# Rescheduling of the per-tile trips on the sync, gpsimd, tensor and vector engines: statistics, maxima, norm scales, projection and shift order in the attention and FFN pipeline

A Trainium2 kernel in raw Bass, reviewed for correctness before it was run.

## The reference

~~~python
import numpy as np
import jax
import jax.numpy as jnp
def _softmax(x, axis=-1):
    return jax.nn.softmax(x, axis=axis)
def _gelu(x):
    return jax.nn.gelu(x, approximate=True)
def _silu(x):
    return jax.nn.silu(x)
def _sigmoid(x):
    return jax.nn.sigmoid(x)
def _layernorm(x, axis=-1, eps=1e-05):
    m = jnp.mean(x, axis=axis, keepdims=True)
    v = jnp.var(x, axis=axis, keepdims=True)
    return (x - m) / jnp.sqrt(v + eps)
def _scatter_add(tgt, idx, src, axis=0):
    return tgt.at[idx].add(src)
def _segment_sum(src, seg, n):
    return jax.ops.segment_sum(src, seg, n)
kernel_name = 'mk_xattn_ffn_d1_seqx_r8_f4d3d4'
def setup_inputs(seed: int=0):
    np.random.seed(seed)
    _w = jnp.asarray
    def _rec_inputs():
        import jax
        import jax.numpy as jnp
        _rk = jax.random.key(seed)
        x = -0.0002928 + 1 * jax.random.normal(jax.random.fold_in(_rk, 1), (64, 64, 256), jnp.float32)
        _lenS = 64 - jax.random.randint(jax.random.fold_in(_rk, 7), (64,), 0, max(1, 64 // 4) + 1, jnp.int32)
        _lenS2 = 64 - jax.random.randint(jax.random.fold_in(_rk, 8), (64,), 0, max(1, 64 // 4) + 1, jnp.int32)
        _ctx_512P = jax.random.normal(jax.random.fold_in(_rk, 11), (64, 16, 64), jnp.float32)
        _ctx_512c = jax.random.dirichlet(jax.random.fold_in(_rk, 511), 0.3 * jnp.ones((16,), jnp.float32), (64, 64))
        _ctx_512t = jnp.einsum('bsk,bkd->bsd', _ctx_512c, _ctx_512P)
        _ctx_512t = _ctx_512t * jax.lax.rsqrt(jnp.mean(jnp.square(_ctx_512t)) + 1e-12) * 0.953939
        ctx_512 = 0.000227908 + 0.99994 * (_ctx_512t + 0.3 * jax.random.normal(jax.random.fold_in(_rk, 611), (64, 64, 64), jnp.float32))
        return (x, ctx_512)
    x, ctx_512 = _rec_inputs()
    def _L0_xattn_setup():
        import jax, jax.numpy as jnp
        import numpy as np
        B, S, L = (2, 128, 128)
        DIM_Q, H, K, D_C, D_CQ, R = (256, 16, 128, 64, 192, 64)
        def _rope_tables(seq_len, dim, dtype):
            inv_freq = 1.0 / 10000.0 ** (jnp.arange(0, dim, 2, dtype=dtype) / dim)
            t = jnp.arange(seq_len, dtype=dtype)
            freqs = t[:, None] * inv_freq[None, :]
            sin = jnp.repeat(jnp.sin(freqs), 2, axis=-1)
            cos = jnp.repeat(jnp.cos(freqs), 2, axis=-1)
            return (sin, cos)
        def _rotate_half(x):
            h = x.shape[-1] // 2
            return jnp.concatenate([-x[..., h:], x[..., :h]], axis=-1)
        key = jax.random.key(seed)
        ks = jax.random.split(key, 8)
        s_in = 1.0 / np.sqrt(DIM_Q)
        s_k = 1.0 / np.sqrt(K)
        s_cq = 1.0 / np.sqrt(D_CQ)
        s_c = 1.0 / np.sqrt(D_C)
        return {'hidden_q': jax.random.normal(ks[0], (B, S, DIM_Q), jnp.float32), 'kv_c': jax.random.normal(ks[1], (B, L, D_C), jnp.float32), 'Wq': jax.random.normal(ks[2], (H * K, DIM_Q), jnp.float32) * s_in, 'w_kc_q': jax.random.normal(ks[3], (H, K, D_CQ), jnp.float32) * s_k, 'w_kc_kv': jax.random.normal(ks[4], (H, K, D_C), jnp.float32) * s_k, 'W_qr': jax.random.normal(ks[5], (H, D_CQ, R), jnp.float32) * s_cq / np.sqrt(R), 'W_kr': jax.random.normal(ks[6], (H, D_C, R), jnp.float32) * s_c, 'Wo': jax.random.normal(ks[7], (DIM_Q, H * K), jnp.float32) * s_k}
    _L0_xattn_all = _L0_xattn_setup()
    _L0_xattn_in = {k: v for k, v in _L0_xattn_all.items() if k in ('Wq', 'w_kc_q', 'w_kc_kv', 'W_qr', 'W_kr', 'Wo')}
    del _L0_xattn_all
    def _L0_ffn_setup():
        import jax, jax.numpy as jnp
        import numpy as np
        EPS_NORM = 1e-12
        EPS_Q = 1e-05
        def simple_rmsnorm(x):
            d = x.shape[-1]
            n = jnp.maximum(jnp.linalg.norm(x, axis=-1, keepdims=True), EPS_NORM)
            return x / n * jnp.sqrt(jnp.asarray(d, x.dtype))
        def activation_quant(x):
            scale = 127.0 / jnp.clip(jnp.max(jnp.abs(x), axis=-1, keepdims=True), EPS_Q, None)
            return jnp.clip(jnp.round(x * scale), -128.0, 127.0) / scale
        def weight_quant(w):
            scale = 1.0 / jnp.clip(jnp.mean(jnp.abs(w)), EPS_Q, None)
            return jnp.clip(jnp.round(w * scale), -1.0, 1.0) / scale
        def bitlinear158(x, w):
            xn = simple_rmsnorm(x)
            xq = xn + jax.lax.stop_gradient(activation_quant(xn) - xn)
            wq = w + jax.lax.stop_gradient(weight_quant(w) - w)
            return jnp.einsum('bsd,od->bso', xq, wq)
        key = jax.random.key(seed)
        k1, k2, k3 = jax.random.split(key, 3)
        dim, inner = (256, 1024)
        x = jax.random.normal(k1, (4, 256, dim), dtype=jnp.float32)
        w1 = jax.random.normal(k2, (inner, dim), dtype=jnp.float32) * 0.02
        w2 = jax.random.normal(k3, (dim, inner), dtype=jnp.float32) * 0.02
        return {'x': x, 'w1': w1, 'w2': w2}
    _L0_ffn_all = _L0_ffn_setup()
    _L0_ffn_in = {k: v for k, v in _L0_ffn_all.items() if k in ('w1', 'w2')}
    del _L0_ffn_all
    return {'x': x, 'ctx_512': ctx_512, 'L0_xattn_Wq': _L0_xattn_in['Wq'], 'L0_xattn_w_kc_q': _L0_xattn_in['w_kc_q'], 'L0_xattn_w_kc_kv': _L0_xattn_in['w_kc_kv'], 'L0_xattn_W_qr': _L0_xattn_in['W_qr'], 'L0_xattn_W_kr': _L0_xattn_in['W_kr'], 'L0_xattn_Wo': _L0_xattn_in['Wo'], 'L0_ffn_w1': _L0_ffn_in['w1'], 'L0_ffn_w2': _L0_ffn_in['w2']}
def reference(x, ctx_512, L0_xattn_Wq, L0_xattn_w_kc_q, L0_xattn_w_kc_kv, L0_xattn_W_qr, L0_xattn_W_kr, L0_xattn_Wo, L0_ffn_w1, L0_ffn_w2):
    import jax
    import jax.numpy as jnp
    def _L0_xattn_ref(hidden_q, kv_c, Wq, w_kc_q, w_kc_kv, W_qr, W_kr, Wo):
        import jax, jax.numpy as jnp
        import numpy as np
        B, S, L = (2, 128, 128)
        DIM_Q, H, K, D_C, D_CQ, R = (256, 16, 128, 64, 192, 64)
        def _rope_tables(seq_len, dim, dtype):
            inv_freq = 1.0 / 10000.0 ** (jnp.arange(0, dim, 2, dtype=dtype) / dim)
            t = jnp.arange(seq_len, dtype=dtype)
            freqs = t[:, None] * inv_freq[None, :]
            sin = jnp.repeat(jnp.sin(freqs), 2, axis=-1)
            cos = jnp.repeat(jnp.cos(freqs), 2, axis=-1)
            return (sin, cos)
        def _rotate_half(x):
            h = x.shape[-1] // 2
            return jnp.concatenate([-x[..., h:], x[..., :h]], axis=-1)
        b, s, _ = hidden_q.shape
        l = kv_c.shape[1]
        q_hk = (hidden_q @ Wq.T).reshape(b, s, H, K)
        q_big = jnp.einsum('bshk,hkq->bshq', q_hk, w_kc_q)
        sin, cos = _rope_tables(l, D_C, kv_c.dtype)
        kv_rope = kv_c * cos[None] + _rotate_half(kv_c) * sin[None]
        q_r = jnp.einsum('bshq,hqr->bhsr', q_big, W_qr)
        k_r = jnp.einsum('bld,hdr->bhlr', kv_rope, W_kr)
        scores = jnp.einsum('bhsr,bhlr->bhsl', q_r, k_r)
        attn = jax.nn.softmax(scores, axis=-1)
        ctx_c = jnp.einsum('bhsl,bld->bhsd', attn, kv_rope)
        ctx_lat = jnp.einsum('bhsd,hkd->bshk', ctx_c, w_kc_kv)
        out = ctx_lat.reshape(b, s, H * K) @ Wo.T
        return out
    def _L0_ffn_ref(x, w1, w2):
        import jax, jax.numpy as jnp
        import numpy as np
        EPS_NORM = 1e-12
        EPS_Q = 1e-05
        def simple_rmsnorm(x):
            d = x.shape[-1]
            n = jnp.maximum(jnp.linalg.norm(x, axis=-1, keepdims=True), EPS_NORM)
            return x / n * jnp.sqrt(jnp.asarray(d, x.dtype))
        def activation_quant(x):
            scale = 127.0 / jnp.clip(jnp.max(jnp.abs(x), axis=-1, keepdims=True), EPS_Q, None)
            return jnp.clip(jnp.round(x * scale), -128.0, 127.0) / scale
        def weight_quant(w):
            scale = 1.0 / jnp.clip(jnp.mean(jnp.abs(w)), EPS_Q, None)
            return jnp.clip(jnp.round(w * scale), -1.0, 1.0) / scale
        def bitlinear158(x, w):
            xn = simple_rmsnorm(x)
            xq = xn + jax.lax.stop_gradient(activation_quant(xn) - xn)
            wq = w + jax.lax.stop_gradient(weight_quant(w) - w)
            return jnp.einsum('bsd,od->bso', xq, wq)
        h = bitlinear158(x, w1)
        h = jax.nn.gelu(h, approximate=False)
        return bitlinear158(h, w2)
    x = x + _L0_xattn_ref(_layernorm(x, axis=-1), ctx_512, L0_xattn_Wq, L0_xattn_w_kc_q, L0_xattn_w_kc_kv, L0_xattn_W_qr, L0_xattn_W_kr, L0_xattn_Wo)
    x = x + _L0_ffn_ref(_layernorm(x, axis=-1), L0_ffn_w1, L0_ffn_w2)
    return x
_drawn_inputs = setup_inputs
def setup_inputs(seed=0):
    import zlib
    import numpy as np
    out = dict(_drawn_inputs(seed))
    spreads = {}
    factors = {}
    for name, (base, spread) in spreads.items():
        noise = np.random.default_rng([zlib.crc32(name.encode()), seed]).standard_normal(out[name].shape)
        drawn = base * np.exp(spread * noise) if base else spread * noise
        out[name] = jnp.asarray(drawn.astype(out[name].dtype))
    for name, factor in factors.items():
        out[name] = (out[name] * factor).astype(out[name].dtype)
    return out
~~~

## The kernel before

This version passed the check below.

Parts that the change does not touch are left out, as marked.

~~~python
from contextlib import ExitStack
import numpy as np
import concourse.bass as bass
from concourse import mybir
F32 = mybir.dt.float32
F32R = mybir.dt.float32r
BF16 = mybir.dt.bfloat16
I32 = mybir.dt.int32
ALU = mybir.AluOpType
ACT = mybir.ActivationFunctionType
AX = mybir.AxisListType
P = 128
B, S, D = 64, 64, 256
L, DC = 64, 64
H, K = 16, 128
DCQ, R = 192, 64
F = 1024
HP = H // 2
KC = D // P
FC = F // P
NT = B * S // P
BB = 4
NB = B // BB
TB = BB * S
SLOTS = HP * 2
MAGIC = 1.5 * 2.0 ** 23
EPS_LN = 1e-5
EPS_Q = 1e-5
EPS_N = 1e-12
GT = 4
NG = NT // GT
GR = 4
GB = 4
NEWTON = 3
RSQRT_OPS = 3 * NEWTON + 2
RSTD_STEPS = 4
PART = 8
WARM = 16
KR = 8
YR = 4
LAST = NT + 10
NORM_STEPS = RSQRT_OPS + 3
def build(nc, x, kv, wq, wk_t, wqr, wkr_t, wkv, wo_t, w1_t, w2_t, consts, out):
    with ExitStack() as ctx:
# ... lines 45 to 119 left out
        d_s = sb("d_s", [P, 2, HP, DC], F32, at)
        kv_s = sb("kv_s", [P, NT, DC], F32, at)
        at_s = sb("at_s", [P, HP, D], F32, [late - 2 * 2 * 512 * 4])
        em_s = sb("em_s", [P, 2, P], F32, [ffn - 2 * D * 4 - KC * P * 4])
# ... lines 124 to 134 left out
        ps = [ctx.enter_context(nc.psum_tensor(f"ps{i}", [P, 512], F32)) for i in range(4)]
        hps = [ctx.enter_context(nc.psum_tensor(f"hps{i}", [P, 1024], F32)) for i in range(2)]
        bank = [ps[0][:, :], ps[1][:, :], ps[2][:, :], ps[3][:, :],
                hps[0][:, 0:512], hps[0][:, 512:1024], hps[1][:, 0:512], hps[1][:, 512:1024]]
        QB, CB, SB, T, O = bank[0:2], bank[2:4], bank[4:6], bank[6], bank[7]
        rinv_d = nc.dram_tensor("rinv_d", [2, 2, 2, 512], F32, kind="Internal").ap()
# ... lines 141 to 147 left out
        names += """x_normed xt_made xt_hi xt_lo queries q_copied scores quad_maxima red_turned row_maxima shifted exp_done
            quad_sums rinv_steps contexts ctx_divided ctx_hi ctx_lo projected residuals x_centred x_squared x_maxima""".split()
        names += """x_scale_steps x_scaled x_rounded hidden gelu_done g_squared g_maxima
            g_scale_steps norm_steps g_scaled g_rounded products outputs kvt_turned kvt_copied""".split()
        sem = {n: ctx.enter_context(nc.semaphore(n)) for n in names}
        def at_least(e, s, value):
            if value > 0:
                e.wait_ge(s, value)
        def rsqrt(e, v, y, t, done, n):
# ... lines 157 to 161 left out
            step(e.tensor_scalar(t.bitcast(I32), v.bitcast(I32), 1, None, ALU.arith_shift_right))
            step(e.tensor_scalar(y.bitcast(I32), t.bitcast(I32), -1.0, float(0x5F3759DF), ALU.mult, ALU.add))
            for _ in range(NEWTON):
                step(e.scalar_tensor_tensor(out=t, in0=y, scalar=-0.5, in1=y, op0=ALU.mult, op1=ALU.mult))
                step(e.scalar_tensor_tensor(out=t, in0=t, scalar=1.0, in1=v, op0=ALU.mult, op1=ALU.mult))
                step(e.scalar_tensor_tensor(out=y, in0=t, scalar=1.5, in1=y, op0=ALU.add, op1=ALU.mult))
            return n
        def statistics(dve, first, last):
            for t in range(first, last + 1):
                if t < last:
                    if t >= 4:
                        dve.wait_ge(sem["bn_means"], t - 3)
                    if t % 4 == 0:
                        dve.wait_ge(sem[f"x_loaded{t // 4}"], 16)
                    dve.bn_stats(st6[:, t % 4, :], xs[:, t, :]).then_inc(sem["bn_stats"], 1)
                if t > first:
                    dve.wait_ge(sem["bn_stats"], t)
                    dve.bn_aggr(mv[:, t - 1, :], st6[:, (t - 1) % 4, :]).then_inc(sem["bn_means"], 1)
        def reciprocal_deviations(pool, part):
            c = slice(4 * part, 4 * part + 4)
            n = part * RSTD_STEPS
            pool.wait_ge(sem["bn_means"], 4 * part + 4)
            pool.tensor_scalar(nw[0][:, c], mv[:, c, 1], EPS_LN, 1.0, ALU.add, ALU.mult).then_inc(sem["rstd_steps"], 1)
            pool.tensor_scalar(nw[1][:, c], mv[:, c, 0], -1.0, 0.0, ALU.mult, ALU.add).then_inc(sem["rstd_steps"], 1)
            pool.wait_ge(sem["rstd_steps"], n + 1)
            pool.tensor_tensor(rstd[:, c], nw[0][:, c], mhalf[:, :], ALU.pow).then_inc(sem["rstd_steps"], 1)
            pool.wait_ge(sem["rstd_steps"], n + 3)
            pool.tensor_tensor(nmean[:, c], nw[1][:, c], rstd[:, c], ALU.mult).then_inc(sem["rstd_steps"], 1)
        hd = DC // 2
        def rope(e, part, done):
            n, c, r = max(part - 1, 0) * 3, slice(PART * part, PART * part + PART), rot[:, (0, 1, 2, 1)[part], :, :]
            if part == 3:
                e.wait_ge(sem["rope_done"], 1)
            def wide(t):
                return t.unsqueeze(1).to_broadcast([P, PART, t.shape[-1]])
            e.tensor_tensor(kvn[:, c, :], kv_s[:, c, :], wide(turn[:, 0:DC]), ALU.mult).then_inc(done, 1)
            e.tensor_tensor(r[:, :, 0:hd], kv_s[:, c, hd:DC], wide(turn[:, DC:DC + hd]), ALU.mult).then_inc(done, 1)
            e.tensor_tensor(r[:, :, hd:DC], kv_s[:, c, 0:hd], wide(turn[:, DC + hd:2 * DC]), ALU.mult).then_inc(done, 1)
            e.wait_ge(done, n + 3)
            return e.tensor_tensor(kvn[:, c, :], kvn[:, c, :], r, ALU.add)
        FLOOR1 = EPS_Q * EPS_N * EPS_LN ** 0.5 / D ** 0.5 * D
        FLOOR2 = EPS_Q * EPS_N / F ** 0.5
        def tile(t):
            return 0 <= t < NT
        def turns(n):
            return range(4 * ((n + 2) // 4), 4 * ((n + 2) // 4) + 4) if n % 4 == 2 and n + 2 < NT else ()
        FOLD = [CB[0], CB[1], O, O]
        USES = [("k", 0), ("e",), ("x", 0), ("a", 0), ("a", 1), ("q", 0, 0), ("q", 0, 1), ("x", 1), ("q", 0, 2), ("q", 0, 3)]
        for n in range(LAST):
            k, b = n // 2 + 1, 2 * (n % 2)
            if n % 2 == 0 and tile(n - 7):
                USES += [("h", n - 7, 0), ("h", n - 7, 1)]
            if k < NB:
                USES.append(("q", k, b))
            if n % 2 and k + 1 < NB:
                USES.append(("x", k + 1))
            if k < NB:
                USES.append(("q", k, b + 1))
            if turns(n):
                USES.append(("k", (n + 2) // 4))
            if n % 2 and tile(n - 7):
                USES += [("h", n - 7, 0), ("h", n - 7, 1)]
        def hscale(a, t):
            return a[:, t // 2, t % 2:t % 2 + 1]
        def gscale(a, t):
            return a[:, t // 2 + 2, 2 + t % 2:3 + t % 2]
        def turn_bank(*use):
# ... lines 229 to 245 left out
        FB, DB, AT = bank[2:4], bank[4:6], [bank[6], bank[7], bank[2], bank[3]]
# ... lines 247 to 252 left out
        def norm_x(pool, t):
            at_least(pool, sem["xt_made"], t // 2)
            if t % 4 == 0:
                pool.wait_ge(sem["rstd_steps"], (t // 4 + 1) * RSTD_STEPS)
            pool.tensor_scalar(xn[:, t % 2, :], xs[:, t, :], rstd[:, t:t + 1], nmean[:, t:t + 1], ALU.mult, ALU.add).then_inc(sem["x_normed"], 1)
        def x_hi(act, k):
            act.wait_ge(sem["xt_made"], k + 1)
# ... lines 260 to 272 left out
        with nc.Block() as block:
            @block.sync
            def _(sp):
                def shift_rows(u):
                    p = u % 2
                    sp.wait_ge(sem["row_maxima"], u + 1)
                    at_least(sp, sem["shifted"], 2 * (u - 1))
                    for gg in range(2):
                        sp.dma_start(shift[BB * gg:BB * gg + 2, p, :].bitcast(F32).rearrange("b (k s) -> b k s", s=32),
                                     nmax[:, p, 32 * gg:32 * gg + 32].bitcast(F32)).then_inc(sem[f"shift_rows{p}"], 16)
                def rinv_rows(u):
                    p = u % 2
# ... lines 285 to 307 left out
                def factors(hh):
                    hs = slice(hh * HP, hh * HP + HP)
                    sp.dma_start(wqr_a[:, hs, :], wqr[0:P, hs, :]).then_inc(sem[f"qr_k_loaded{hh}"], 16)
                    sp.dma_start(wk_a[:, hs, :], wk_t[0:P, hs, :]).then_inc(sem[f"qr_k_loaded{hh}"], 16)
                def query_weights(hh):
                    hs = slice(hh * HP, hh * HP + HP)
                    sp.dma_start(wq_s[:, hs, :], wq[:, hs, :]).then_inc(sem[f"wq_loaded{hh}"], 16)
                def load_x(part):
                    c = slice(4 * part, 4 * part + 4)
                    sp.dma_start(xs[:, c, :], x[:, c, :]).then_inc(sem[f"x_loaded{part}"], 16)
                def swap_kv(part):
                    c = slice(PART * part, PART * part + PART)
                    sp.dma_start(kvs[0:DC, c, :], kvn[DC:P, c, :]).then_inc(sem["kv_swapped"], 16)
                    sp.dma_start(kvs[DC:P, c, :], kvn[0:DC, c, :]).then_inc(sem["kv_swapped"], 16)
# ... lines 322 to 326 left out
                factors(1)
                load_x(0)
                query_weights(0)
                query_weights(1)
                sp.dma_start(em_s[:, :, :].rearrange("p b c -> p (b c)"), consts[:, 2 * DC:2 * DC + 2 * P]).then_inc(sem["em_loaded"], 16)
                load_x(1)
                sp.wait_ge(sem["t_made"], 2)
                sp.dma_start(w1_s[:, :, :], w1_t.rearrange("(a p) n -> p a n", p=P)).then_inc(sem["w1_loaded"], 16)
                sp.wait_ge(sem["first_turned"], 1)
                swap_kv(0)
                sp.dma_start(kv_s[:, PART:NT, :], kv[:, PART:NT, :]).then_inc(sem["kv_rest_loaded"], 16)
                for n in range(LAST + 1):
                    if n % 2 == 0 and tile(n - 6):
                        turn_x(n - 6)
                        turn_x(n - 5)
                    if n % 2 and tile(n - 10):
                        turn_g(n - 10)
                    if tile(n):
                        shift_rows(n)
                    if n == 0:
                        sp.dma_start(w2_s[:, :, :], w2_t.rearrange("(a p) n -> p a n", p=P)).then_inc(sem["w2_loaded"], 16)
                    if 1 <= n < 7:
                        load_x(n + 1)
                    if n in (3, 4, 5):
                        sp.wait_ge(sem["rope_done"], n - 2)
                        swap_kv(n - 2)
                    if n % 2 and tile(n - 9):
                        turn_g(n - 9)
                    if tile(n - 1):
                        rinv_rows(n - 1)
                        rinv_spread(n - 1)
                    if tile(n - 11):
                        store(n - 11)
                sp.wait_ge(sem["out_stored0"], 16 * (NT // 2))
                sp.wait_ge(sem["out_stored1"], 16 * (NT // 2))
            @block.gpsimd
            def _(pool):
# ... lines 364 to 368 left out
                def centre(t):
                    pool.wait_ge(sem["residuals"], t + 1)
                    if t == 0:
                        pool.wait_ge(sem["rope_done"], 3)
                    at_least(pool, sem["x_squared"], t - YR + 1)
                    at_least(pool, sem["x_maxima"], t - YR + 1)
                    at_least(pool, sem["x_scaled"], t - YR + 1)
                    pool.tensor_scalar(yc[:, t % YR, :], xs[:, t, :], -float(D), xsum[:, t:t + 1], ALU.mult, ALU.add).then_inc(sem["x_centred"], 1)
                def x_round(t):
                    pool.wait_ge(sem["x_scale_steps"], 2 * (t // 2 + 1))
                    at_least(pool, sem["x_rounded"], t)
                    pool.tensor_scalar(xa[:, :], yc[:, t % YR, :], c1[:, t:t + 1], MAGIC, ALU.mult, ALU.add).then_inc(sem["x_scaled"], 1)
                    pool.wait_ge(sem["x_scaled"], t + 1)
                    at_least(pool, sem[f"xqt_turned{t % 2}"], 16 * (t // 2))
                    pool.tensor_scalar(xq[:, t % 2, :], xa[:, :], 1.0, -MAGIC, ALU.mult, ALU.add).then_inc(sem["x_rounded"], 1)
                def g_round(t):
                    pool.wait_ge(sem["g_scale_steps"], 2 * (t // 2 + 1))
                    at_least(pool, sem["g_rounded"], t)
                    pool.tensor_scalar(tq[:, :], g[:, t % GB, :], c2[:, t:t + 1], MAGIC, ALU.mult, ALU.add).then_inc(sem["g_scaled"], 1)
                    pool.wait_ge(sem["g_scaled"], t + 1)
                    at_least(pool, sem[f"gqt_turned{t % 2}"], 16 * (t // 2))
                    pool.tensor_scalar(qb[:, t % 2, :], tq[:, :], 1.0, -MAGIC, ALU.mult, ALU.add).then_inc(sem["g_rounded"], 1)
                def ternary_1():
                    pool.wait_ge(sem["w_rounded"], 2)
                    for c in range(KC):
                        pool.tensor_scalar(w1q[:, c, :], w1_s[:, c, :], 1.0, -MAGIC, ALU.mult, ALU.add).then_inc(sem["w_ternary"], 1)
                def ternary_2(step):
                    for c in range(2):
                        w = w2_s[:, 4 * c:4 * c + 4, :]
                        if step == 0:
                            pool.wait_ge(sem["w_mean_steps"], 8)
                            pool.tensor_scalar(w, w, wscale[:, 1:2], 1.0, ALU.mult, ALU.min).then_inc(sem["w2_rounded"], 1)
                        else:
                            pool.wait_ge(sem["w2_rounded"], 2 * step - 1 + c)
                        if step == 1:
                            pool.tensor_scalar(w, w, -1.0, MAGIC, ALU.max, ALU.add).then_inc(sem["w2_rounded"], 1)
                        if step == 2:
                            pool.tensor_scalar(w2q[:, 4 * c:4 * c + 4, :], w, 1.0, -MAGIC, ALU.mult, ALU.add).then_inc(sem["w_ternary"], 1)
                pool.memset(ones[:, :], 1.0).then_inc(sem["const_set"], 1)
                pool.memset(mhalf[:, :], -0.5).then_inc(sem["eps_set"], 1)
                pool.memset(kvn[:, NT - 1, :], 0.0).then_inc(sem["const_set"], 1)
                for k, w in ((0, D), (1, F)):
                    pool.memset(least[:, 2 * k:2 * k + 2], EPS_N ** 2 * (EPS_LN * D ** 2 if k == 0 else 1.0) / w).then_inc(sem["eps_set"], 1)
                pool.memset(level[:, 0:2], -1.0 / 127.0).then_inc(sem["eps_set"], 1)
                pool.memset(level[:, 2:4], 1.0 / 127.0).then_inc(sem["eps_set"], 1)
                pool.memset(shift[:, :, :].bitcast(F32), 0.0).then_inc(sem["const_set"], 1)
                pool.memset(red[:, :, :], 1.0).then_inc(sem["const_set"], 1)
                pool.wait_ge(sem["eps_set"], 1)
                reciprocal_deviations(pool, 0)
                for t in range(4):
                    norm_x(pool, t)
                reciprocal_deviations(pool, 1)
                pool.wait_ge(sem["turn_loaded"], 16)
                pool.wait_ge(sem["kv_rest_loaded"], 16)
                rope(pool, 1, sem["rope_steps"]).then_inc(sem["rope_done"], 1)
                for n in range(LAST):
                    if n in (0, 1):
                        pool.wait_ge(sem["end_made"], 1)
                        rope(pool, n + 2, sem["rope_steps"]).then_inc(sem["rope_done"], 1)
                    if n % 2 == 0 and 4 <= n < 16:
                        reciprocal_deviations(pool, n // 2)
                    if n % 2 == 0 and tile(n - 6):
                        x_round(n - 6)
                        x_round(n - 5)
                    if n % 2 and tile(n - 9):
                        g_round(n - 9)
                    if tile(n - 2):
                        ctx_lo(n - 2, 0)
                        ctx_lo(n - 2, 1)
                    if tile(n - 3):
                        centre(n - 3)
                    if n % 2 == 0 and tile(n + 4):
                        norm_x(pool, n + 4)
                        norm_x(pool, n + 5)
                    if n % 2 == 0 and tile(n - 9):
                        g_round(n - 9)
                    if n == 2:
                        ternary_1()
                    if 3 <= n < 6:
                        ternary_2(n - 3)
            @block.scalar
            def _(act):
                def q_out(k, b):
                    act.wait_ge(sem["queries"], 4 * k + b + 1)
                    at_least(act, sem["scores"], 2 * (k - 1))
                    act.activation(qf[:, k % 2, 2 * b:2 * b + 2, :], turn_bank("q", k, b).rearrange("p (h t) -> p h t", t=TB), ACT.Copy).then_inc(sem["q_copied"], 1)
                def kvt_out(m):
# ... lines 456 to 472 left out
                def gelu(t, half):
                    act.wait_ge(sem["hidden"], 2 * t + half + 1)
                    if half == 0:
                        act.wait_ge(sem["norm_steps"], NORM_STEPS * (t // 2 + 1))
                        at_least(act, sem["g_scaled"], t - GB + 1)
                        at_least(act, sem["g_maxima"], t - GB + 1)
                        at_least(act, sem["g_squared"], t - GB + 1)
                    act.activation(g[:, t % GB, 512 * half:512 * half + 512], turn_bank("h", t, half), ACT.Gelu, scale=hscale(scl, t)).then_inc(sem["gelu_done"], 1)
                def square_g(t):
                    act.wait_ge(sem["gelu_done"], 2 * t + 2)
                    at_least(act, sem["g_squared"], t)
                    act.wait_ge(sem["x_squared"], min(t + 5, NT))
                    act.activation(sqj[:, :], g[:, t % GB, :], ACT.Square, scale=float(F) ** -0.5, accum_out=gscale(stat, t)).then_inc(sem["g_squared"], 1)
                def w_sum(k, part):
                    w = (w1_s[:, part // 2, 512 * (part % 2):512 * (part % 2) + 512], w2_s[:, 2 * part:2 * part + 2, :].rearrange("p a n -> p (a n)"))[k]
# ... lines 488 to 575 left out
            def _(pe):
# ... lines 577 to 596 left out
                def scores(u):
# ... lines 598 to 609 left out
                    m.then_inc(sem["scores"], 1)
                def turned(u):
                    if u < NT:
                        pe.wait_ge(sem["quad_maxima"], 2 * u + 2)
# ... lines 614 to 627 left out
                def shifts(u):
                    pe.wait_ge(sem[f"shift_rows{u % 2}"], 32 * (u // 2 + 1))
                    if u == 0:
                        pe.wait_ge(sem["em_set"], 1)
                    for b in range(2):
                        pe.matmul(SB[b], em[:, b, :], shift[:, u % 2, :], start=False, stop=True, skip_group_check=True).then_inc(sem["shifted"], 1)
                def contexts(u):
# ... lines 635 to 642 left out
                    m.then_inc(sem["contexts"], 1)
                def project(u, half):
                    if half == 0:
                        pe.wait_ge(sem["ctx_lo"], 2 * u + 2)
# ... lines 647 to 672 left out
                def down(t):
                    pe.wait_ge(sem[f"gqt_turned{t % 2}"], 16 * (t // 2 + 1))
                    pe.wait_ge(sem["residuals"], min(t + 8, NT))
                    if t == 0:
                        pe.wait_ge(sem["w_ternary"], 4)
# ... lines 678 to 695 left out
                def second_fold(hh):
# ... lines 697 to 699 left out
                    for j in range(4):
                        for e in range(2):
                            half, o = slice(R * e, R * e + R), 256 * hh + j * DC
                            m = pe.matmul(DB[e][:, o:o + DC], t_s[half, 4 * hh + j, :], wkr_s[half, 8 * hh + 2 * j + e, :],
                                          start=True, stop=True, skip_group_check=True)
# ... lines 705 to 725 left out
                def end_t():
                    free_bank(pe, "e")
                    pe.wait_ge(sem["const_set"], 2)
                    pe.transpose(turn_bank("e")[:, 0:P], kvn[:, NT - 1:NT + 1, :].rearrange("p j d -> p (j d)"), ident[:, :]).then_inc(sem["end_made"], 1)
                pe.wait_ge(sem["const_set"], 1)
                idle(O, WARM)
# ... lines 732 to 746 left out
                third_fold(1)
                queries(0, 0)
                turn_a(2)
                turn_a(3)
                queries(0, 1)
                x_t(pe, 1)
                queries(0, 2)
                queries(0, 3)
                for n in range(LAST):
                    k, b = n // 2 + 1, 2 * (n % 2)
                    if tile(n):
                        scores(n)
                    if n % 2 == 0 and tile(n - 7):
                        up(n - 7, 0)
                        up(n - 7, 1)
                    if k < NB:
                        queries(k, b)
                    if n % 2 and k + 1 < NB:
                        x_t(pe, k + 1)
                    if n == 3:
                        pe.wait_ge(sem["b_lo_done"], HP // 2)
                    if tile(n - 3):
                        project(n - 3, 0)
                    if n <= NT:
                        turned(n)
                    if tile(n - 3):
                        project(n - 3, 1)
                    if 0 < n < 3:
                        fold_out(n + 1)
                    if k < NB:
                        queries(k, b + 1)
                    if n % 2 and tile(n - 7):
                        up(n - 7, 0)
                    if n == 0:
                        idle(CB[0], 8)
                    if n in (0, 2):
                        w_total(n // 2)
                    if tile(n):
                        shifts(n)
                    if n == 0:
                        pe.wait_ge(sem["wkv_loaded"], 16)
# ... lines 788 to 796 left out
                    if tile(n - 10):
                        down(n - 10)
                    if n % 2 and tile(n - 7):
                        up(n - 7, 1)
            @block.vector
            def _(dve):
                def quadrant_max(u, b):
                    if b == 0:
                        dve.wait_ge(sem["scores"], u + 1)
                        if u == 0:
                            dve.wait_ge(sem["const_set"], 4)
                    dve.tensor_reduce(red[:, u % 2, 16 * b:16 * b + 16], SB[b].rearrange("p (k s) -> p k s", s=32), AX.X, ALU.max,
                                      apply_transpose=True).then_inc(sem["quad_maxima"], 1)
                def quadrant_sum(u, b):
# ... lines 811 to 815 left out
                def row_max(u):
                    dve.wait_ge(sem["red_turned"], u + 1)
                    at_least(dve, sem[f"shift_rows{u % 2}"], 32 * (u // 2))
                    dve.tensor_reduce(nmax[:, u % 2, :].rearrange("p (g s) -> p g s", s=32),
                                      T[0:32, 0:P].rearrange("p (g a s) -> p g s a", g=2, a=2), AX.X, ALU.max, negate=True).then_inc(sem["row_maxima"], 1)
                def row_sum(u):
                    hi = slice(64, 96)
                    dve.wait_ge(sem["red_turned"], u + 2)
                    dve.tensor_reduce(rs[hi, u % 2, :].rearrange("p (g s) -> p g s", s=32),
# ... lines 825 to 828 left out
                def divide(u, b):
# ... lines 830 to 833 left out
                    dve.tensor_tensor(cr[:, :, b * S:(b + 1) * S], CB[b].rearrange("p (h s) -> p h s", s=S),
                                      rb[:, b, :].rearrange("p (h s) -> p h s", s=S), ALU.mult).then_inc(sem["ctx_divided"], 1)
                def residual(t):
                    dve.wait_ge(sem["projected"], t + 1)
                    dve.scalar_tensor_tensor(out=xs[:, t, :], in0=O[:, 0:D], scalar=1.0, in1=xs[:, t, :], op0=ALU.mult, op1=ALU.add,
                                             accum_out=xsum[:, t:t + 1]).then_inc(sem["residuals"], 1)
                def x_max(t):
                    dve.wait_ge(sem["x_centred"], t + 1)
                    dve.tensor_reduce(hscale(amax, t), yc[:, t % YR, :], AX.X, ALU.max, apply_absolute_value=True).then_inc(sem["x_maxima"], 1)
                def x_scale(p):
                    c = slice(2 * p, 2 * p + 2)
                    dve.wait_ge(sem["x_maxima"], 2 * p + 2)
                    dve.scalar_tensor_tensor(out=gm[:, c], in0=amax[:, p, 0:2], scalar=FLOOR1, in1=level[:, 0:2], op0=ALU.max, op1=ALU.mult).then_inc(sem["x_scale_steps"], 1)
                    dve.wait_ge(sem["x_scale_steps"], 2 * p + 1)
                    dve.reciprocal(c1[:, c], gm[:, c]).then_inc(sem["x_scale_steps"], 1)
                def g_max(t):
                    dve.wait_ge(sem["gelu_done"], 2 * t + 2)
                    dve.tensor_reduce(gscale(amax, t), g[:, t % GB, :], AX.X, ALU.max, apply_absolute_value=True).then_inc(sem["g_maxima"], 1)
                def g_scale(p):
                    c = slice(2 * p, 2 * p + 2)
                    dve.wait_ge(sem["g_maxima"], 2 * p + 2)
                    dve.scalar_tensor_tensor(out=gm[:, c], in0=amax[:, p + 2, 2:4], scalar=FLOOR2, in1=level[:, 2:4], op0=ALU.max, op1=ALU.mult).then_inc(sem["g_scale_steps"], 1)
                    dve.wait_ge(sem["g_scale_steps"], 2 * p + 1)
                    dve.reciprocal(c2[:, c], gm[:, c]).then_inc(sem["g_scale_steps"], 1)
                def norms(j):
                    c = slice(2 if j >= NB else 0, 2 if j < 2 else 4)
                    v, r, t, m, s = fw[0][:, c], fw[1][:, c], fw[2][:, c], amax[:, j, c], scl[:, j, c]
                    done, n = sem["norm_steps"], NORM_STEPS * j
                    if j < NB:
                        dve.wait_ge(sem["x_squared"], 2 * j + 2)
                        dve.wait_ge(sem["x_maxima"], 2 * j + 2)
                    if j >= 2:
                        dve.wait_ge(sem["g_squared"], 2 * j - 2)
                        dve.wait_ge(sem["g_maxima"], 2 * j - 2)
                    at_least(dve, done, n)
                    dve.scalar_tensor_tensor(out=v, in0=stat[:, j, c], scalar=1.0, in1=least[:, c], op0=ALU.mult, op1=ALU.max).then_inc(done, 1)
                    dve.wait_ge(done, n + 1)
                    rsqrt(dve, v, r, t, done, n + 1)
                    dve.scalar_tensor_tensor(out=t, in0=r, scalar=1.0, in1=m, op0=ALU.mult, op1=ALU.mult).then_inc(done, 1)
                    dve.wait_ge(done, n + NORM_STEPS - 1)
                    dve.scalar_tensor_tensor(out=s, in0=t, scalar=EPS_Q, in1=wfactor[:, c], op0=ALU.max, op1=ALU.mult).then_inc(done, 1)
                def finish(t):
                    dve.wait_ge(sem["products"], t + 1)
                    dve.wait_ge(sem["norm_steps"], NORM_STEPS * (t // 2 + 3))
                    at_least(dve, sem[f"out_stored{t % 2}"], 16 * (t // 2))
                    dve.scalar_tensor_tensor(out=yo[:, t % 2, :], in0=O[:, D:2 * D], scalar=gscale(scl, t),
                                             in1=xs[:, t, :], op0=ALU.mult, op1=ALU.add).then_inc(sem["outputs"], 1)
                def w_means(k):
                    c = slice(k, k + 1)
                    dve.wait_ge(sem["w_totals"], k + 1)
                    dve.tensor_reduce(wtotal[:, c], T[:, 2 * P + 4 * k:2 * P + 4 * k + 4], AX.X, ALU.add).then_inc(sem["w_mean_steps"], 1)
                    dve.wait_ge(sem["w_mean_steps"], 4 * k + 1)
                    dve.tensor_scalar(wmean[:, c], wtotal[:, c], 1.0 / (F * D), EPS_Q, ALU.mult, ALU.max).then_inc(sem["w_mean_steps"], 1)
                    dve.tensor_scalar(wfactor[:, 2 * k:2 * k + 2], wtotal[:, c].to_broadcast([P, 2]), 1.0 / (F * D * 127.0), EPS_Q / 127.0,
                                      ALU.mult, ALU.max).then_inc(sem["w_mean_steps"], 1)
                    dve.wait_ge(sem["w_mean_steps"], 4 * k + 2)
                    dve.reciprocal(wscale[:, c], wmean[:, c]).then_inc(sem["w_mean_steps"], 1)
                    dve.wait_ge(sem["w_mean_steps"], 4 * k + 4)
                def ternary(n):
                    if n == 0:
                        dve.tensor_scalar(w1_s[:, :, :], w1_s[:, :, :], wscale[:, 0:1], 1.0, ALU.mult, ALU.min).then_inc(sem["w_rounded"], 1)
                    else:
                        dve.wait_ge(sem["w_rounded"], 1)
                        dve.tensor_scalar(w1_s[:, :, :], w1_s[:, :, :], -1.0, MAGIC, ALU.max, ALU.add).then_inc(sem["w_rounded"], 1)
                def b_lo(q):
                    dve.wait_ge(sem["b_hi_done"], q + 1)
# ... lines 900 to 907 left out
                def a_lo(q):
                    dve.wait_ge(sem["a_hi"], q + 1)
                    o = slice((q // 2) * 512, (q // 2 + 1) * 512)
                    dve.tensor_tensor(al[:, q % 2, o], turned_a(q), ah[:, q % 2, o].bitcast(F32), ALU.subtract).then_inc(sem["a_lo_done"], 1)
                dve.wait_ge(sem["turn_loaded"], 16)
                dve.wait_ge(sem["kv_loaded"], 16)
                rope(dve, 0, sem["first_steps"]).then_inc(sem["first_turned"], 1)
                dve.wait_ge(sem["first_turned"], 1)
                dve.tensor_copy(kvn[:, NT, :], kvn[:, 0, :]).then_inc(sem["first_turned"], 1)
                statistics(dve, 0, 4)
                d_out(0)
                dve.wait_ge(sem["end_made"], 1)
# ... lines 920 to 923 left out
                a_lo(0)
                a_lo(1)
                dve.wait_ge(sem["em_loaded"], 16)
                dve.tensor_copy(em[:, :, :], em_s[:, :, :]).then_inc(sem["em_set"], 1)
                at_out(1)
                statistics(dve, 4, 6)
                a_lo(2)
                a_lo(3)
                x_lo(dve, 1)
                statistics(dve, 6, 8)
                for n in range(LAST):
                    k = n // 2 + 1
                    if tile(n):
                        quadrant_max(n, 0)
                        quadrant_max(n, 1)
                    if tile(n - 4):
                        x_max(n - 4)
                    if n % 2 == 0 and 0 <= (n - 6) // 2 < NB + 2:
                        norms((n - 6) // 2)
                    if tile(n):
                        row_max(n)
                    if tile(n - 1):
                        row_sum(n - 1)
                    if tile(n - 2):
                        divide(n - 2, 0)
                        divide(n - 2, 1)
                    if n % 2 and k + 1 < NB:
                        x_lo(dve, k + 1)
                    if tile(n - 3):
                        residual(n - 3)
                    if n % 2 and tile(n - 5):
                        x_scale((n - 5) // 2)
                    if n % 2 == 0 and tile(n - 8):
                        g_max(n - 8)
                        g_max(n - 7)
                        g_scale((n - 8) // 2)
                        if tile(n - 10):
                            finish(n - 10)
                    if n in (0, 2):
                        w_means(n // 2)
                    if n < 2:
                        ternary(n)
                    if tile(n):
                        quadrant_sum(n, 0)
                        quadrant_sum(n, 1)
                    if tile(n - 10) and (n % 2 or not tile(n - 8)):
                        finish(n - 10)
                    if n == 0:
                        b_lo(0)
                    if n < 3:
                        b_lo(n + 1)
                    if 2 <= n < 14:
                        statistics(dve, 4 + 2 * n, 6 + 2 * n)
def _constants():
    inv = (1.0 / np.float32(10000.0) ** (np.arange(0, DC, 2, dtype=np.float32) / np.float32(DC))).astype(np.float32)
    a = np.arange(L, dtype=np.float32)[:, None] * inv[None, :]
    sin, cos = np.repeat(np.sin(a), 2, axis=-1), np.repeat(np.cos(a), 2, axis=-1)
    sin[:, :DC // 2] *= -1
    c = np.zeros((P, 2 * DC + 2 * BB * P + P), np.float32)
    c[:, 0:DC], c[:, DC:2 * DC] = np.tile(cos, (2, 1)), np.tile(sin, (2, 1))
    for b in range(BB):
        for gg in range(2):
            at = 2 * DC + b * P + gg * 64
            c[BB * gg + b, at:at + 64] = 1
            at += BB * P
            c[BB * gg + b, at:at + 64] = 1
            c[2 * BB + BB * gg + b, at:at + 64] = 1
    c[:, 2 * DC + 2 * BB * P:] = np.eye(P, dtype=np.float32)
    return c
def kernel(x, ctx_512, L0_xattn_Wq, L0_xattn_w_kc_q, L0_xattn_w_kc_kv, L0_xattn_W_qr, L0_xattn_W_kr, L0_xattn_Wo, L0_ffn_w1, L0_ffn_w2):
# ... lines 994 to 997 left out
    ins = {
        "x": lay(x, (NT, P, D), (1, 0, 2)),
        "kv": lay(ctx_512, (B // 2, P, DC), (1, 0, 2)),
        "wq": lay(L0_xattn_Wq, (H, K, D), (1, 0, 2)),
# ... lines 1002 to 1011 left out
    aps = {n: nc.dram_tensor(n, a.shape, mybir.dt.from_np(a.dtype), kind="ExternalInput").ap() for n, a in ins.items()}
    aps["out"] = nc.dram_tensor("out", (P, NT, D), F32, kind="ExternalOutput").ap()
# ... lines 1014 to 1018 left out
~~~

## The change

The change shortens the critical chain from scores to softmax to context. The turned maxima, the row maxima and the shift rows are issued earlier in each trip, and feed-forward work moves behind them. GELU maxima and their quantization scales are now made one tile per trip instead of two tiles on even trips. The norm scales move to odd trips after the residual. The LayerNorm statistics are spread over trips 2 to 11 by a small table, and the gpsimd deviations move to match.

~~~diff
--- before.py
+++ after.py
@@ -176,8 +176,9 @@
                     dve.bn_stats(st6[:, t % 4, :], xs[:, t, :]).then_inc(sem["bn_stats"], 1)
                 if t > first:
                     dve.wait_ge(sem["bn_stats"], t)
                     dve.bn_aggr(mv[:, t - 1, :], st6[:, (t - 1) % 4, :]).then_inc(sem["bn_means"], 1)
+        STATS = (8, 10, 12, 15, 18, 21, 24, 26, 28, 30, 32)
         def reciprocal_deviations(pool, part):
             c = slice(4 * part, 4 * part + 4)
             n = part * RSTD_STEPS
             pool.wait_ge(sem["bn_means"], 4 * part + 4)
@@ -338,12 +339,12 @@
                 for n in range(LAST + 1):
                     if n % 2 == 0 and tile(n - 6):
                         turn_x(n - 6)
                         turn_x(n - 5)
+                    if tile(n):
+                        shift_rows(n)
                     if n % 2 and tile(n - 10):
                         turn_g(n - 10)
-                    if tile(n):
-                        shift_rows(n)
                     if n == 0:
                         sp.dma_start(w2_s[:, :, :], w2_t.rearrange("(a p) n -> p a n", p=P)).then_inc(sem["w2_loaded"], 16)
                     if 1 <= n < 7:
                         load_x(n + 1)
@@ -381,9 +382,9 @@
                     pool.wait_ge(sem["x_scaled"], t + 1)
                     at_least(pool, sem[f"xqt_turned{t % 2}"], 16 * (t // 2))
                     pool.tensor_scalar(xq[:, t % 2, :], xa[:, :], 1.0, -MAGIC, ALU.mult, ALU.add).then_inc(sem["x_rounded"], 1)
                 def g_round(t):
-                    pool.wait_ge(sem["g_scale_steps"], 2 * (t // 2 + 1))
+                    pool.wait_ge(sem["g_scale_steps"], 2 * (t + 1))
                     at_least(pool, sem["g_rounded"], t)
                     pool.tensor_scalar(tq[:, :], g[:, t % GB, :], c2[:, t:t + 1], MAGIC, ALU.mult, ALU.add).then_inc(sem["g_scaled"], 1)
                     pool.wait_ge(sem["g_scaled"], t + 1)
                     at_least(pool, sem[f"gqt_turned{t % 2}"], 16 * (t // 2))
@@ -424,10 +425,8 @@
                 for n in range(LAST):
                     if n in (0, 1):
                         pool.wait_ge(sem["end_made"], 1)
                         rope(pool, n + 2, sem["rope_steps"]).then_inc(sem["rope_done"], 1)
-                    if n % 2 == 0 and 4 <= n < 16:
-                        reciprocal_deviations(pool, n // 2)
                     if n % 2 == 0 and tile(n - 6):
                         x_round(n - 6)
                         x_round(n - 5)
                     if n % 2 and tile(n - 9):
@@ -436,8 +435,10 @@
                         ctx_lo(n - 2, 0)
                         ctx_lo(n - 2, 1)
                     if tile(n - 3):
                         centre(n - 3)
+                    if n == 4 or n % 2 and 7 <= n < 16:
+                        reciprocal_deviations(pool, n // 2)
                     if n % 2 == 0 and tile(n + 4):
                         norm_x(pool, n + 4)
                         norm_x(pool, n + 5)
                     if n % 2 == 0 and tile(n - 9):
@@ -758,19 +759,23 @@
                         scores(n)
                     if n % 2 == 0 and tile(n - 7):
                         up(n - 7, 0)
                         up(n - 7, 1)
+                        if tile(n - 3):
+                            project(n - 3, 0)
+                        if n <= NT:
+                            turned(n)
                     if k < NB:
                         queries(k, b)
                     if n % 2 and k + 1 < NB:
                         x_t(pe, k + 1)
+                    if (n % 2 or not tile(n - 7)) and n <= NT:
+                        turned(n)
                     if n == 3:
                         pe.wait_ge(sem["b_lo_done"], HP // 2)
                     if tile(n - 3):
-                        project(n - 3, 0)
-                    if n <= NT:
-                        turned(n)
-                    if tile(n - 3):
+                        if n % 2 or not tile(n - 7):
+                            project(n - 3, 0)
                         project(n - 3, 1)
                     if 0 < n < 3:
                         fold_out(n + 1)
                     if k < NB:
@@ -848,13 +853,13 @@
                     dve.reciprocal(c1[:, c], gm[:, c]).then_inc(sem["x_scale_steps"], 1)
                 def g_max(t):
                     dve.wait_ge(sem["gelu_done"], 2 * t + 2)
                     dve.tensor_reduce(gscale(amax, t), g[:, t % GB, :], AX.X, ALU.max, apply_absolute_value=True).then_inc(sem["g_maxima"], 1)
-                def g_scale(p):
-                    c = slice(2 * p, 2 * p + 2)
-                    dve.wait_ge(sem["g_maxima"], 2 * p + 2)
-                    dve.scalar_tensor_tensor(out=gm[:, c], in0=amax[:, p + 2, 2:4], scalar=FLOOR2, in1=level[:, 2:4], op0=ALU.max, op1=ALU.mult).then_inc(sem["g_scale_steps"], 1)
-                    dve.wait_ge(sem["g_scale_steps"], 2 * p + 1)
+                def g_scale(t):
+                    c = slice(t, t + 1)
+                    dve.wait_ge(sem["g_maxima"], t + 1)
+                    dve.scalar_tensor_tensor(out=gm[:, c], in0=gscale(amax, t), scalar=FLOOR2, in1=level[:, 2:3], op0=ALU.max, op1=ALU.mult).then_inc(sem["g_scale_steps"], 1)
+                    dve.wait_ge(sem["g_scale_steps"], 2 * t + 1)
                     dve.reciprocal(c2[:, c], gm[:, c]).then_inc(sem["g_scale_steps"], 1)
                 def norms(j):
                     c = slice(2 if j >= NB else 0, 2 if j < 2 else 4)
                     v, r, t, m, s = fw[0][:, c], fw[1][:, c], fw[2][:, c], amax[:, j, c], scl[:, j, c]
@@ -935,35 +940,36 @@
                     k = n // 2 + 1
                     if tile(n):
                         quadrant_max(n, 0)
                         quadrant_max(n, 1)
-                    if tile(n - 4):
-                        x_max(n - 4)
-                    if n % 2 == 0 and 0 <= (n - 6) // 2 < NB + 2:
-                        norms((n - 6) // 2)
                     if tile(n):
                         row_max(n)
                     if tile(n - 1):
                         row_sum(n - 1)
+                    if tile(n - 4):
+                        x_max(n - 4)
                     if tile(n - 2):
                         divide(n - 2, 0)
                         divide(n - 2, 1)
                     if n % 2 and k + 1 < NB:
                         x_lo(dve, k + 1)
                     if tile(n - 3):
                         residual(n - 3)
+                    if n % 2 and 0 <= (n - 7) // 2 < NB + 2:
+                        norms((n - 7) // 2)
                     if n % 2 and tile(n - 5):
                         x_scale((n - 5) // 2)
-                    if n % 2 == 0 and tile(n - 8):
+                    if tile(n - 8):
                         g_max(n - 8)
-                        g_max(n - 7)
-                        g_scale((n - 8) // 2)
-                        if tile(n - 10):
+                        g_scale(n - 8)
+                        if n % 2 == 0 and tile(n - 10):
                             finish(n - 10)
                     if n in (0, 2):
                         w_means(n // 2)
                     if n < 2:
                         ternary(n)
+                    if 2 <= n < 12:
+                        statistics(dve, STATS[n - 2], STATS[n - 1])
                     if tile(n):
                         quadrant_sum(n, 0)
                         quadrant_sum(n, 1)
                     if tile(n - 10) and (n % 2 or not tile(n - 8)):
@@ -971,10 +977,8 @@
                     if n == 0:
                         b_lo(0)
                     if n < 3:
                         b_lo(n + 1)
-                    if 2 <= n < 14:
-                        statistics(dve, 4 + 2 * n, 6 + 2 * n)
 def _constants():
     inv = (1.0 / np.float32(10000.0) ** (np.arange(0, DC, 2, dtype=np.float32) / np.float32(DC))).astype(np.float32)
     a = np.arange(L, dtype=np.float32)[:, None] * inv[None, :]
     sin, cos = np.repeat(np.sin(a), 2, axis=-1), np.repeat(np.cos(a), 2, axis=-1)
~~~

## The check

The check is the build for the chip, then a run in the instruction-level simulator with its race detector on. The run must end, and the outputs must be finite and agree with the reference within bounds. The ways it can end:

A. it passes
B. a data race: two accesses to the same memory (SBUF, PSUM or DRAM) that nothing orders, a PSUM bank conflict among them
C. a semaphore race: a wait that different increments can meet, or an increment or clear that is not ordered with a wait and can change what the wait sees
D. deadlock or hang: instructions wait on each other for ever, whether the build finds the cycle, the simulator stops, or the run times out
E. NaN or inf turns up in an output or on the way
F. wrong values: finite, but they differ from the reference by more than the check allows
G. a read of memory that was never written or still holds another tile's data, or an access out of bounds
H. the build refuses the kernel: no space, an operand or instruction that the hardware rules do not allow, or a check of the builder such as low-precision accumulation
I. the chip stops the program with an error

## The review, before the run

**Highest risk: `norms` against `finish` on the vector engine.** `norm_steps` rises only inside `norms(j)`, by NORM_STEPS = 3·3+2+3 = 14 per call: one floor step, 11 rsqrt steps and two closing steps. After `norms(j)` the count is 14(j+1).

The new call is `if n % 2 and 0 <= (n - 7) // 2 < NB + 2: norms((n - 7) // 2)`. So `norms(0)` runs at n=7, `norms(1)` at n=9 and `norms(2)` at n=11.

`finish` is unchanged: `dve.wait_ge(sem["norm_steps"], NORM_STEPS * (t // 2 + 3))`. It needs `norms(t//2 + 2)`, because `gscale(scl, t)` is column group `t // 2 + 2`.

`finish(0)` is called at n=10, through `if n % 2 == 0 and tile(n - 10): finish(n - 10)` inside `if tile(n - 8)`. It waits for 42. The vector engine has done only `norms(0)` and `norms(1)`, so the count is 28. The missing 14 come from `norms(2)`, which stands in trip 11 of the same instruction stream.

The Trainium skill's "Advanced Engine Details and Errata" has engine instructions queued in order, each waiting for its semaphore. "PSUM — Partial Sum Buffer" calls the VectorE queue strict FIFO. Nothing behind the wait can overtake it, and no other visible code increments `norm_steps`.

In the old order, `norms((n - 6) // 2)` ran at even n, so `norms(2)` came in trip 10 ahead of `finish(0)`. On odd trips the new order still works: `finish(1)` at n=11 follows `norms(2)`. Every even trip from 10 is one trip short.

The stall spreads. `quadrant_sum(10)` and `quadrant_max(11)` never run, so tensor waits in `turned(11)`, sync waits for `row_maxima`, and the other engines starve.

**Other waits of `norms`.** At odd n it wants `x_maxima` ≥ n-5 and `g_maxima` ≥ n-9. `x_max(n-4)` and trip n-1's `g_max(n-9)` more than cover these. `gelu(n-7, 0)` needs `norms((n-7)//2)`, now made in trip n, before tensor's `up(n-6, 0)` needs the bank back. This looks safe as far as the shown code goes.

**GELU scales.** `g_scale(t)` adds two steps per tile and waits for `2 * t + 1`; `g_round(t)` waits for `2 * (t + 1)`. `g_scale(n-9)` is in vector trip n-1 and `g_round(n-9)` in gpsimd trip n. Counts and one-column slices agree. `level[:, 2:3]` is written by a memset.

**Statistics.** STATS covers 8 to 32 without a gap over n=2..11. The table reaches 12 at n=3, 18 at n=5, 21 at n=6, 24 at n=7, 28 at n=9 and 32 at n=11. Deviations for parts 2 to 7 need 12, 16, 20, 24, 28 and 32 at gpsimd trips 4, 7, 9, 11, 13 and 15. `norm_x` at n=8 uses part 3 from n=7. Each `x_loaded` wait still occurs at t%4==0, and the `st6` ring is guarded by `t - 3`.

**Tensor order.** Each `project(u, 0)`, `project(u, 1)` and `turned(u)` is still emitted exactly once, including n=32 and n=34. The order of `up`, `queries` and `x_t` is unchanged, so it still matches USES. The `b_lo_done` wait still precedes `project(0, 0)` at n=3.

**Bank O.** `down` keeps its `residuals` wait. The guard on `project` lies in omitted lines, but its place relative to `down` and `finish` is unchanged. No new bank conflict is visible.

**Sync.** `shift_rows(n)` only moves ahead of `turn_g(n-10)`. Its own waits are unchanged.

**Numerics.** The arithmetic is the same, so no NaN or value drift is expected before the stall.

The least trusted place is `finish(n - 10)` on even trips against the new trip of `norms`.

A 2%, B 2%, C 1%, D 93%, E 0.5%, F 0.5%, G 0.5%, H 0.3%, I 0.2%.

Forecast: D.

## The result

The version deadlocked.

~~~text
DeadlockException: Deadlock detected!
simulate(): machine quiescent with 6 timeline(s) still parked — deadlock:
  core 0 I-1045: parked on SemWait { wait: SyncWait { sync_type: semaphore, id: 182, ant_name: Some("ctx_hi"), wait_mode: sem_ge_imm, wait_value: Some(19), wait_reg: None }, receive_overhead_ns: 8 }
  core 0 I-2046: parked on SemWait { wait: SyncWait { sync_type: semaphore, id: 181, ant_name: Some("ctx_divided"), wait_mode: sem_ge_imm, wait_value: Some(19), wait_reg: None }, receive_overhead_ns: 4 }
  core 0 I-306: parked on SemWait { wait: SyncWait { sync_type: semaphore, id: 175, ant_name: Some("row_maxima"), wait_mode: sem_ge_imm, wait_value: Some(12), wait_reg: None }, receive_overhead_ns: 0 }
  core 0 I-4014: parked on SemWait { wait: SyncWait { sync_type: semaphore, id: 173, ant_name: Some("quad_maxima"), wait_mode: sem_ge_imm, wait_value: Some(24), wait_reg: None }, receive_overhead_ns: 12 }
  core 0 I-6737: parked on SemWait { wait: SyncWait { sync_type: semaphore, id: 197, ant_name: Some("norm_steps"), wait_mode: sem_ge_imm, wait_value: Some(42), wait_reg: None }, receive_overhead_ns: 7 }
  core 0 I-6739: parked on DeviceAcquire { device: Engine { engine: DVE, component: WAIT_STAGE }, role: OTHER, parts: DeviceParts { mask: 65535, mode: 0 } }
  Core 0: DVE waits for an instruction of its own.
  Core 0: DVE is stuck at I-6737 (TensorScalarPtr, kernel.py:884): norm_steps (Sem197) is 28 and must be >= 42. DVE I-6779 (TensorScalarPtr, kernel.py:874) would add 1, but comes 24 instructions after this wait, on the same engine; 223 more instructions would add to it.
  Core 0: SP is stuck at I-306 (EventSemaphore, just before kernel.py:282): row_maxima (Sem175) is 11 and must be >= 12. DVE I-6757 (TensorReduce, kernel.py:824) would add 1, but comes 12 instructions after I-6737, where DVE is stuck; 20 more instructions would add to it.
  Core 0: PE is stuck at I-4014 (EventSemaphore, just before kernel.py:623): quad_maxima (Sem173) is 22 and must be >= 24. DVE I-6753 (TensorReduce, kernel.py:813) would add 1, but comes 9 instructions after I-6737, where DVE is stuck; 41 more instructions would add to it.
  Core 0: PL is stuck at I-1045 (EventSemaphore, just before kernel.py:368): ctx_hi (Sem182) is 18 and must be >= 19. ACT I-2047 (Activation, kernel.py:468) would add 1, but comes 1 instruction after I-2046, where ACT is stuck; 45 more instructions would add to it.
[cut]
~~~

## The repair

A later version passed the same check. Against the failing version:

~~~diff
--- before.py
+++ after.py
@@ -948,20 +948,20 @@
                     if tile(n - 4):
                         x_max(n - 4)
                     if tile(n - 2):
                         divide(n - 2, 0)
                         divide(n - 2, 1)
                     if n % 2 and k + 1 < NB:
                         x_lo(dve, k + 1)
                     if tile(n - 3):
                         residual(n - 3)
-                    if n % 2 and 0 <= (n - 7) // 2 < NB + 2:
-                        norms((n - 7) // 2)
+                    if n % 2 == 0 and 0 <= (n - 6) // 2 < NB + 2:
+                        norms((n - 6) // 2)
                     if n % 2 and tile(n - 5):
                         x_scale((n - 5) // 2)
                     if tile(n - 8):
                         g_max(n - 8)
                         g_scale(n - 8)
                         if n % 2 == 0 and tile(n - 10):
                             finish(n - 10)
                     if n in (0, 2):
                         w_means(n // 2)
~~~

## Why

**The fault.** `finish` was left where it was, while `norms`, which feeds it, moved one trip later on the same engine:

`if n % 2 and 0 <= (n - 7) // 2 < NB + 2: norms((n - 7) // 2)`

`norm_steps` rises only in `norms`, by NORM_STEPS = 11 + 3 = 14 per call. After `norms(j)` it stands at 14(j + 1).

In vector code order, `norms(0)` is in trip 7 and `norms(1)` in trip 9. Then comes `finish(0)` in trip 10, through `if n % 2 == 0 and tile(n - 10): finish(n - 10)`. After it comes `norms(2)` in trip 11.

`finish(0)` runs `dve.wait_ge(sem["norm_steps"], NORM_STEPS * (t // 2 + 3))`, which is 14 · 3 = 42. The two calls before it have given 28. So the waiter stands ahead of its only supplier in one in-order instruction stream, and neither can move.

**The tool message.** "norm_steps (Sem197) is 28 and must be >= 42" gives both numbers. The next increment "comes 24 instructions after this wait, on the same engine; 223 more instructions would add to it". That makes 224 increments still ahead, which is 14 for each of the 16 calls `norms(2)` to `norms(17)`.

The other engines follow from this:

- Tensor waits for `quad_maxima` 24, which `turned(11)` asks for (2 · 11 + 2). It stands at 22, as trips 0 to 10 give two each.
- Sync waits for `row_maxima` 12, which `shift_rows(11)` asks for. It stands at 11.
- The scalar engine waits for `ctx_divided` 19. The calls `divide(0)` to `divide(8)`, up to trip 10, give 18, and `divide(9, 0)` is in trip 11.
- Gpsimd waits for `ctx_hi` 19, which the scalar engine would raise one instruction after its own wait.

**The repair.** One statement changes, to `if n % 2 == 0 and 0 <= (n - 6) // 2 < NB + 2: norms((n - 6) // 2)`. It keeps the new place after `residual`. `norms(2)` is now in trip 10, ahead of `finish(0)`.

In general, on an even trip n the count after `norms` is 14((n - 6)/2 + 1) = 7(n - 4). `finish(n - 10)` asks for 14((n - 10)/2 + 3) = 7(n - 4), so it is met exactly. On an odd trip `finish` asks for 7(n - 5), which the trip before has already given.

The repaired call also meets its own wait on GELU maxima. `norms(2)` wants `g_maxima` ≥ 2, and `g_max(0)` and `g_max(1)` are in trips 8 and 9. The last call, `norms(17)` in trip 40, wants 32, and `g_max(31)` is in trip 39.

This cures the fault, since the data `finish` reads from `scl` is made before it is read. No wait was weakened.

**Lines with no part in it.** The repair leaves STATS and the moved deviations, the earlier `shift_rows`, the `turned` and `project` order and the one-tile `g_max` and `g_scale` as they were, and that version passed. Moving `norms` behind `row_max` and `residual` within the trip is also kept. Only the parity and the index were wrong.

**Not settled.** The tool text is cut. Other cures are not run.

## On a chip

It would hang on a chip too: the Trainium skill's "PSUM — Partial Sum Buffer" calls the VectorE queue strict FIFO, so `norms(2)` cannot overtake the wait in `finish(0)`. Its "Debugging Trainium Hangs" lists an unsatisfiable set of semaphore waits as a cause of kernel hangs, which end at the execution timeout. No chip run is shown.

## The review in hindsight

The review was right in both letter and cause. The deciding step was to treat the moved `norms` as a supplier and look up its consumers in the same stream: "`finish(0)` is called at n=10" and "It waits for 42. The vector engine has done only `norms(0)` and `norms(1)`, so the count is 28."

The tool printed the same two numbers. The review also compared the old order, where `norms(2)` came in trip 10 ahead of `finish(0)`, and saw that odd trips still work. The stall first shows in trip 10 because `finish(0)`, the first `finish` of all, stands there.

Its account of the spread holds as well. Tensor is parked where `turned(11)` waits, and sync is parked on `row_maxima`.

STATS, the GELU scale counts, the tensor order and the sync order, which it passed as safe, are unchanged in the version that passed. No real flaw shows in the argument.

## What to carry to other kernels

When a producer in a software-pipelined loop moves to another trip or another parity, list every wait on its semaphore, including those in code that the change leaves alone. For each, work out the count reached in code order just before the wait, on even and on odd trips. When producer and waiter sit on the same in-order engine, the producer must come first in the stream, because nothing behind a blocked wait can run. On such an engine, a wait that was met exactly, with no spare count, can never be met once its producer slips behind the waiter in the stream.
